# A change to a kernel

A Trainium2 kernel in raw Bass for eight cores. Each change is traced through the code before it is run; then its result is given, and at the end why.

## The inputs

From the reference program:

~~~python
kernel_name = 'mk_recurrent_d1_jaxref_1024_19e06c'
def setup_inputs(seed: int = 0):
    np.random.seed(seed)
    _w = jnp.asarray
    def _L0_attn_setup():
        import jax, jax.numpy as jnp
        import numpy as np
        EMBED_DIM = 1024
        NUM_HEADS = 16
        CONTEXT = 250
        MAX_PERIOD = 10000.0
        HEAD_DIM = EMBED_DIM // NUM_HEADS
        def _apply_rope(q, k):
            B, H, T, D = q.shape
            ds = jnp.arange(D // 2, dtype=jnp.float32)
            freqs = jnp.exp(ds * (-np.log(MAX_PERIOD) * 2.0 / D))
            ts = jnp.arange(T, dtype=jnp.float32)
            ang = ts[:, None] * freqs[None, :]
            cos = jnp.cos(ang)
            sin = jnp.sin(ang)
            def rot(x):
                xr = x.reshape(B, H, T, D // 2, 2)
                xa, xb = (xr[..., 0], xr[..., 1])
                ya = xa * cos - xb * sin
                yb = xa * sin + xb * cos
                return jnp.stack([ya, yb], axis=-1).reshape(B, H, T, D)
            return (rot(q), rot(k))
        key = jax.random.key(seed)
        k1, k2, k3 = jax.random.split(key, 3)
        B, T = (2, 2048)
        query = jax.random.normal(k1, (B, T, EMBED_DIM), jnp.float32)
        in_proj_w = jax.random.normal(k2, (3 * EMBED_DIM, EMBED_DIM), jnp.float32) * EMBED_DIM ** (-0.5)
        out_proj_w = jax.random.normal(k3, (EMBED_DIM, EMBED_DIM), jnp.float32) * EMBED_DIM ** (-0.5)
        return {'query': query, 'in_proj_w': in_proj_w, 'out_proj_w': out_proj_w}
    _L0_attn_in = _L0_attn_setup()
    def _L0_ffn_setup():
        import jax, jax.numpy as jnp
        import numpy as np
        import math
        D_IN = 1024
        FEATURES = (4096, 4096, 1024)
        BATCH, SEQ = (8, 2048)
        def _conn_dense(kernel_bool, x):
            w = jnp.where(kernel_bool, jnp.float32(1.0), jnp.float32(-1.0))
            return x @ w
        key = jax.random.key(seed)
        kx, kk0, kk1, kk2 = jax.random.split(key, 4)
        x = jax.random.normal(kx, (BATCH, SEQ, D_IN), dtype=jnp.float32)
        k0 = jax.random.randint(kk0, (2 * D_IN, FEATURES[0]), 0, 2).astype(jnp.bool_)
        k1 = jax.random.randint(kk1, (FEATURES[0], FEATURES[1]), 0, 2).astype(jnp.bool_)
        k2 = jax.random.randint(kk2, (FEATURES[1], FEATURES[2]), 0, 2).astype(jnp.bool_)
        s0 = jnp.asarray(1.0 / math.sqrt(2 * D_IN), dtype=jnp.float32)
        s1 = jnp.asarray(1.0 / math.sqrt(FEATURES[0]), dtype=jnp.float32)
        s2 = jnp.asarray(1.0 / math.sqrt(FEATURES[1]), dtype=jnp.float32)
        return {'x': x, 'k0': k0, 'k1': k1, 'k2': k2, 's0': s0, 's1': s1, 's2': s2}
    _L0_ffn_in = _L0_ffn_setup()
    _d = {
        "L0_attn_query": _L0_attn_in["query"],
        "L0_attn_in_proj_w": _L0_attn_in["in_proj_w"],
        "L0_attn_out_proj_w": _L0_attn_in["out_proj_w"],
        "L0_ffn_k0": _L0_ffn_in["k0"],
        "L0_ffn_k1": _L0_ffn_in["k1"],
        "L0_ffn_k2": _L0_ffn_in["k2"],
        "L0_ffn_s0": _L0_ffn_in["s0"],
        "L0_ffn_s1": _L0_ffn_in["s1"],
        "L0_ffn_s2": _L0_ffn_in["s2"],
    }
    _x0 = _d["L0_attn_query"]
    _d["L0_attn_query"] = jax.random.normal(jax.random.fold_in(jax.random.key(seed), 1), (8, 2048, 1024), dtype=_x0.dtype)
    del _x0
    return _d
~~~

## The kernel

This version passes the check below. Parts that the changes do not touch are left out, as marked.

~~~python
import numpy as np
import ml_dtypes
import concourse.bass as bass
import concourse.mybir as mybir
from concourse.bass_utils import run_bass_kernel_spmd
F32 = mybir.dt.float32
F16 = mybir.dt.float16
BF16 = mybir.dt.bfloat16
F8 = mybir.dt.float8e4
U8 = mybir.dt.uint8
U16 = mybir.dt.uint16
U32 = mybir.dt.uint32
AF = mybir.ActivationFunctionType
ALU = mybir.AluOpType
T_SEQ = 2048
DM = 1024
NB = 4
# ... lines 18 to 24 stand in the diff
LEFT = {1: "a11", 2: "a12", 3: "s4", 4: "a22", 5: "a21", 6: "s2", 7: "s3"}
BANK = {1: 0, 2: 0, 6: 1, 7: 1, 4: 1, 5: 2, 3: 2}
RAW = {1: 0, 2: 2, 3: 3}
TSUM = {5: 0, 6: 1, 7: 2, 4: 3}
# ... lines 29 to 41 left out
def build_nc():
# ... lines 43 to 57 left out
    dw2 = nc.dram_tensor("w2s", [4, 2, 128, 4096], U8, kind="Internal")
    dwb = nc.dram_tensor("wps", [16, 128, 2048], BF16, kind="Internal")
    def sbuf(name, shape, dtype):
        return nc.alloc_sbuf_tensor(name, shape, dtype)
    def at(name, shape, dtype, base, off):
        return nc.alloc_sbuf_tensor_at(name, shape, dtype, offset=nc.lookup_mloc(base).addr + off)
# ... lines 64 to 70 stand in the diff
    vv = [sbuf(f"v{i}", [128, 1024], BF16) for i in range(6)]
    att = sbuf("att", [128, 24 * 1024], U8)
    xb = sbuf("xb", [128, 1024], F32)
    xr = sbuf("xr", [128, 1024], F16)
# ... lines 75 to 80 stand in the diff
    mng = sbuf("mng", [128, 8], F32)
    sums = sbuf("sums", [128, 8], F32)
    rec = sbuf("rec", [128, 8], F32)
    eps, fin, sg, sab = small[:, 0:1], small[:, 1:2], small[:, 2:5], small[:, 5:8]
    sc = small[:, 8:11]
    ident = at("ident", [128, 128], F16, s2[0], 0)
# ... lines 87 to 89 left out
    first = [at(f"first{i}", [128, 4096], U8, h2, i * 8192 + 4096) for i in range(4)]
    Tb = [at(f"T{i}", [128, 768], F32, att, i * 3072) for i in range(2)]
# ... lines 92 to 99 left out
    ps = [nc.alloc_psum_tensor(f"ps{i}", [128, 512], F32) for i in range(8)]
    def sem(name):
        return nc.alloc_semaphore(name)
# ... lines 103 to 119 left out
    s_w2b = sem("dma_w2_T4_store")
    s_Q = [sem(f"dma_Q{i}") for i in range(4)]
    s_ob = [sem(f"dma_ob{i}") for i in range(4)]
    s_out = [sem(f"dma_out{i}") for i in range(4)]
# ... lines 124 to 129 stand in the diff
    p_v = sem("pe_v")
    p_sc = sem("pe_scores")
    p_av = sem("pe_av")
    p_xT = sem("pe_xT")
    p_op = sem("pe_outproj")
    a_f0 = sem("act_f0")
    a_s1 = sem("act_s1")
    a_c11 = sem("act_c11")
    a_r22 = sem("act_c22")
    a_r21 = sem("act_c21")
    a_r12 = sem("act_c12")
# ... lines 141 to 143 left out
    a_av = sem("act_av")
# ... lines 145 to 147 left out
    a_t2 = sem("act_T2")
    a_t4 = sem("act_T4")
    a_t2w = sem("act_w2_T2")
    a_t4w = sem("act_w2_T4")
    d_s2 = sem("dve_s2")
    d_s3 = sem("dve_s3")
    d_c22 = sem("dve_c22")
    d_c21 = sem("dve_c21")
    d_c12 = sem("dve_c12")
    v_h1 = sem("dve_h1_sums")
# ... lines 158 to 163 left out
    v_conv = sem("dve_conv")
# ... lines 165 to 167 left out
    v_t1 = sem("dve_T1")
    v_t3 = sem("dve_T3")
    v_y = sem("dve_block0_B21")
    v_c11 = sem("dve_block0_B11")
    v_c22 = sem("dve_block0_B22")
# ... lines 173 to 186 left out
        swmask += [2 * i + 1, 2 * i]
    def wg(b, g):
        return 10 * b + g
    def wg2(b, c):
# ... lines 191 to 196 stand in the diff
    ring_loads = [0] * 8
    def ring_add(key, slot):
        ring_loads[slot] += 1
        ring[key] = (slot, ring_loads[slot])
# ... lines 201 to 206 left out
    K2_SLOT = {(0, 0): 0, (0, 1): 1, (1, 0): 2, (2, 0): 3, (1, 1): 4, (2, 1): 5, (3, 0): 6, (3, 1): 7}
    for (qi, i), slot in K2_SLOT.items():
        ring_add(("k2", qi, i), slot)
    ring_seq = []
# ... lines 211 to 219 stand in the diff
    for n, key in enumerate(ring_seq):
        ring_add(key, n % 8)
    def ring_wait(e, key):
        slot, count = ring[key]
        e.wait_ge(s_F[slot], 16 * count)
    def ring_tile(key):
# ... lines 226 to 235 stand in the diff
                    conv_no[("f2", b, m, i)] = len(conv_no) + 1
    def wp_tile(kind, j):
        return j % 2 if kind == "qk" else 2 + j % 2
# ... lines 239 to 269 left out
    def x3_tile(g):
        return first[0] if g == 0 else ringP[g % 2]
    def x2_tile(g):
        return first[1] if g == 0 else ringP[2]
    def y_tile(g):
        return first[2] if g == 0 else ringP[3]
    def quad(h, name):
        return h[:, QUAD[name] * 4096:(QUAD[name] + 1) * 4096]
# ... lines 278 to 284 left out
    def ring_key_free(key):
# ... lines 286 to 300 left out
        if kind == "k2":
# ... lines 302 to 304 left out
            if qi == 1:
                return [(p_w, f2_done(0, 1, 7)), (s_w2a, 16 * 2)]
            if qi == 2:
                return [(p_w, f2_done(0, 1, 4)), (s_w2b, 16 * 2)]
            return [(p_w, f2_done(0, 1, 3))]
# ... lines 310 to 316 stand in the diff
        def _(e):
            held = {}
            def load(key, src):
                slot, _n = ring[key]
                for s, val in held.get(slot, []):
                    e.wait_ge(s, val)
                e.dma_start(ringF[slot][:], src).then_inc(s_F[slot], 16)
                held[slot] = ring_key_free(key)
            def load_seq(n):
                key = ring_seq[n]
                if key[0] == "d":
                    if key[1] == 1:
                        e.wait_ge(s_dst[key[2] % 4], 16 * 2)
                    load(key, dw0.ap()[key[2]])
                elif key[0] == "f1":
                    _k, b, g, m = key
                    if m in RAW:
                        load(key, dk1.ap()[g, RAW[m]])
                    else:
                        load(key, dw1.ap()[g, TSUM[m]])
                else:
                    _k, b, m, i = key
                    if m in RAW:
                        load(key, dk2.ap()[RAW[m], i])
                    else:
                        load(key, dw2.ap()[TSUM[m], i])
            def load_r(g, qi):
                load(("r", g, qi), dk1.ap()[g, qi])
            def prob_transpose(b, s):
                c, h = divmod(s, 2)
                e.wait_ge(v_p, 32 * b + 2 * s + 2)
                if 8 * b + c >= 2:
# ... lines 349 to 354 stand in the diff
                dst = xn[:].rearrange("p (c n) -> p c n", c=8)[:, :, j * 128:(j + 1) * 128]
                e.dma_start_transpose(dst, xr[:]).then_inc(s_xT, 16)
            def load_q(b, kind, j):
# ... lines 358 to 379 left out
            def load_tables(b):
                if b:
                    e.wait_ge(a_av, 8 * b)
                cols = slice(b * 512, (b + 1) * 512)
                e.dma_start(cosb[:], dcos.ap()[:, cols]).then_inc(s_tab, 16)
                e.dma_start(sinb[:], dsin.ap()[:, cols]).then_inc(s_tab, 16)
# ... lines 386 to 403 left out
            for b in range(NB):
                base = 78 * (b - 1)
                if b:
                    load_seq(base + 8)
                    load_seq(base + 9)
                    for r in range(8):
                        if r in (1, 2, 3, 5, 6, 7):
                            load_seq(base + 8 + [0, 2, 3, 4, 0, 5, 6, 7][r])
                        if b >= 2 and r < 6 or 4 <= r < 6:
                            load_q(b, "qk", r + 2)
                        if r == 5:
                            load_q(b, "v", 2)
# ... lines 416 to 426 stand in the diff
                        elif pos == 5 and g + 2 < 8:
                            load_r(g + 2, 1)
                        elif pos == 6 and g + 2 < 8:
                            load_r(g + 2, 2)
                        elif pos == 0 and 1 <= g < 7:
# ... lines 432 to 462 left out
            for n in range(8):
                tt, fh = out_tile(NB - 1, n)
                e.wait_ge(v_out, 8 * (NB - 1) + n + 1)
                rows = slice((NB - 1) * 512 + tt * 128, (NB - 1) * 512 + (tt + 1) * 128)
                e.dma_start(dout.ap()[rows, fh * 512:fh * 512 + 512], ob[n % 4][:]).then_inc(s_fin[n % 4], 16)
            for i in range(4):
                e.wait_ge(s_out[i], 16 * 2 * (NB - 1))
                e.wait_ge(s_fin[i], 16 * 2)
        @block.gpsimd
        def _(e):
# ... lines 473 to 629 left out
        def _(e):
            bank_free = {}
            def wait_bank(bk):
                if bk in bank_free:
                    e.wait_ge(*bank_free[bk])
            def ln_transposes(t):
# ... lines 636 to 639 left out
                src = xr0 if t % 2 else xr
                for c in range(8):
                    ins = e.transpose(ps[bk][:].bitcast(F16)[:, c * 128:(c + 1) * 128],
# ... lines 643 to 645 left out
            def f0_unit(b, g, u):
# ... lines 647 to 652 left out
                else:
                    key = ("d", b, g)
                    ring_wait(e, key)
                w = ring_tile(key)[:].bitcast(F8)
                for kc in range(8):
                    col = (u * 8 + kc) * 128
                    ins = e.matmul(ps[bk][:], w[:, col:col + 128], xn[:, kc * 512:kc * 512 + 512],
                                   start=kc == 0, stop=kc == 7)
                ins.then_inc(p_f0, 1)
# ... lines 662 to 671 left out
            def qk_unit(b, g, isk):
# ... lines 673 to 676 left out
                for kc in range(8):
                    col = (isk * 8 + kc) * 128
                    ins = e.matmul(ps[bk][:], w[:, col:col + 128], xn[:, kc * 512:kc * 512 + 512],
                                   start=kc == 0, stop=kc == 7)
                ins.then_inc(p_qk, 1)
                bank_free[bk] = (v_rope, 16 * b + 2 * g + isk + 1)
            def v_unit(b, g):
# ... lines 684 to 688 left out
                for kc in range(8):
                    w = ringP[wp_tile("v", 2 * half + kc // 4)][:].bitcast(BF16)
                    ins = e.matmul(ps[bk][:], xn[:, kc * 512 + tt * 128:kc * 512 + tt * 128 + 128],
                                   w[:, kc % 4 * 512:kc % 4 * 512 + 512], start=kc == 0, stop=kc == 7)
                ins.then_inc(p_v, 1)
                bank_free[bk] = (a_v, 8 * b + g + 1)
            def scores(b, s):
                c = s // 2
                e.wait_ge(v_rope, 16 * b + 2 * c + 2)
                for j in range(2):
                    i = 2 * (s % 2) + j
# ... lines 700 to 706 stand in the diff
                                       qT[o:o + 64, c * 512 + i * 128:c * 512 + i * 128 + 128],
                                       kT[o:o + 64, c * 768 + i * 128 + f:c * 768 + i * 128 + 384],
                                       start=True, stop=True)
                        ins.then_inc(p_sc, 1)
                        bank_free[bk] = (v_ttr, 2 * n + hh + 1)
            def attend(b, c):
                if c == 0:
# ... lines 714 to 720 stand in the diff
                        kt = 4 * b + i - 2 + o // 128
# ... lines 722 to 748 stand in the diff
                if g == 0:
                    if m == 1:
                        e.wait_ge(a_f0, 32 * b + 30)
                    if m == 6:
                        e.wait_ge(v_h1, 8 * b + 8)
                if m == 2:
                    e.wait_ge(a_s1, w_no + 1)
                elif m == 7:
                    e.wait_ge(d_s2, w_no + 1)
                elif m == 4:
                    e.wait_ge(d_s3, w_no + 1)
                elif m == 3:
                    e.wait_ge(d_c22, w_no + 1)
                w = w[:].bitcast(F8)
                a = quad(h1, LEFT[m])
                fresh = m in (1, 6, 5)
                for fc in range(2):
                    for kc in range(16):
                        col = (fc * 16 + kc) * 128
                        ins = e.matmul(ps[bk][:, fc * 256:fc * 256 + 256], w[:, col:col + 128],
                                       a[:, kc * 256:kc * 256 + 256],
                                       start=fresh and fc == 0 and kc == 0, stop=fc == 1 and kc == 15,
                                       skip_group_check=True)
                ins.then_inc(p_w, 1)
                if m == 2:
                    bank_free[0] = (a_c11, w_no + 1)
                elif m == 4:
                    bank_free[1] = (d_c21, w_no + 1)
                elif m == 3:
                    bank_free[2] = (d_c12, w_no + 1)
            def product2(b, c, m):
                w_no = wg2(b, c)
# ... lines 781 to 794 stand in the diff
                elif m == 7:
                    e.wait_ge(d_s2, w_no + 1)
                elif m == 4:
                    e.wait_ge(d_s3, w_no + 1)
                elif m == 3:
                    e.wait_ge(d_c22, w_no + 1)
                a = quad(h2, LEFT[m]) if m in (1, 2, 4, 5) else quad(h1, {6: "a12", 7: "a11", 3: "a22"}[m])
                fresh = m in (1, 6, 5)
                for kc in range(16):
# ... lines 804 to 815 left out
                    else:
                        key = ("f2", b, m, i)
                        if kc % 8 == 0 and c == 0:
                            if m in RAW:
                                e.wait_ge(v_conv, conv_no[key])
                            else:
                                ring_wait(e, key)
                        w = ring_tile(key)[:].bitcast(F8)
                    ins = e.matmul(ps[bk][:], a[:, kc * 256 + c * 128:kc * 256 + c * 128 + 128],
                                   w[:, kc % 8 * 512:kc % 8 * 512 + 512], start=fresh and kc == 0, stop=kc == 15,
                                   skip_group_check=True)
                ins.then_inc(p_w, 1)
# ... lines 828 to 833 left out
            def outproj(b, n):
                tt, fh = out_tile(b, n)
                bk = 6 + n % 2
                if n == 0:
                    e.wait_ge(a_av, 8 * b + 8)
# ... lines 839 to 841 left out
                for c in range(8):
                    w = ringP[WO_TILE[2 * fh + c // 4]][:].bitcast(BF16)
                    ins = e.matmul(ps[bk][:], qT[:, c * 512 + tt * 128:c * 512 + tt * 128 + 128],
                                   w[:, c % 4 * 512:c % 4 * 512 + 512], start=c == 0, stop=c == 7)
                ins.then_inc(p_op, 1)
# ... lines 847 to 851 left out
            for b in range(NB):
# ... lines 853 to 863 left out
                for t in range(56):
                    g, pos = divmod(t, 7)
                    if t % 3 == 0 and t // 3 < 16:
# ... lines 867 to 873 stand in the diff
                    product2(b, k % 2, F2_ORDERS[b][k // 2])
        @block.scalar
        def _(e):
            def ln_inv(t):
# ... lines 878 to 881 left out
                e.activation(lnst[:, o + 15:o + 16], lnst[:, o + 14:o + 15], AF.Exp, scale=-0.5).then_inc(a_inv, 1)
            def ln_evict(t):
                e.wait_ge(p_xT, t + 1)
                dst = xn[:].rearrange("p (c n) -> p c n", c=8)[:, :, t * 128:(t + 1) * 128]
                src = ps[7 - t % 2][:].bitcast(F16).rearrange("p (c n) -> p c n", c=8)
                e.copy(dst, src).then_inc(a_xT, 1)
            def cast(b, n):
# ... lines 889 to 900 left out
                e.copy(ringP[t][:].bitcast(BF16), stage[n % 4][:]).then_inc(a_cast, 1)
            def f0_evict(b, g, u):
# ... lines 903 to 905 left out
                dst = h1[:, 0:16384].rearrange("p (kh th kc n) -> p kh th kc n", kh=2, th=2, kc=16)[:, kh, :, 2 * g + fc]
                e.activation(dst, ps[k % 3][:].rearrange("p (th n) -> p th n", th=2), AF.Relu,
                             scale=sg[:, 0:1]).then_inc(a_f0, 1)
            def exps(b, s, j):
# ... lines 910 to 914 left out
                for hh in range(2):
                    e.wait_ge(v_ttr, 2 * n + hh + 1)
                    dst = Pb[s % 2][:, (2 * j + hh) * 384 + f:(2 * j + hh) * 384 + 384]
                    src = Tb[n % 2][:, hh * 384 + f:hh * 384 + 384]
                    col = 2 * (n % 4) + hh
                    e.activation(dst, src, AF.Exp, bias=mng[:, col:col + 1], scale=-1.0,
# ... lines 921 to 929 stand in the diff
                if m == 1:
                    e.wait_ge(p_w, f1_done(b, g, 1))
                    if w_no >= 2:
                        e.wait_ge(a_r21, w_no - 1)
                    e.copy(s1[par][:], ps[0][:]).then_inc(a_s1, 1)
                elif m == 2:
                    e.wait_ge(p_w, f1_done(b, g, 2))
                    e.activation(h2_part("a11", g), ps[0][:], AF.Relu, scale=sg[:, 1:2]).then_inc(a_c11, 1)
                elif m == 5:
                    e.wait_ge(d_c22, w_no + 1)
                    e.activation(h2_part("a22", g), s3[par][:], AF.Relu, scale=sg[:, 1:2]).then_inc(a_r22, 1)
                elif m == 4:
                    e.wait_ge(d_c21, w_no + 1)
                    e.activation(h2_part("a21", g), s1[par][:], AF.Relu, scale=sg[:, 1:2]).then_inc(a_r21, 1)
                elif m == 3:
                    e.wait_ge(d_c12, w_no + 1)
                    e.activation(h2_part("a12", g), s2[par][:], AF.Relu, scale=sg[:, 1:2]).then_inc(a_r12, 1)
            def t_cast(g, which, half):
                cols = slice(half * 2048, half * 2048 + 2048)
                if which == 2:
                    t, s, bias, scale = x2_tile(g), a_t2, 3.0, -2.0
                else:
                    t, s, bias, scale = ring_tile(("r", g, 2)), a_t4, -4.0, 2.0
# ... lines 953 to 955 left out
            def silu(b, m, c, src):
# ... lines 957 to 961 left out
                e.activation(gb[n % 2][:], src, AF.Silu, scale=fin[:]).then_inc(s, 1)
            def w2_cast(which, i):
                if which == 2:
                    w, s, bias, scale = quad(h1, "s4")[:, i * 2048:(i + 1) * 2048].bitcast(U8), a_t2w, 3.0, -2.0
                else:
                    w, s, bias, scale = ring_tile(("k2", 2, i))[:], a_t4w, -4.0, 2.0
                e.wait_ge(v_x4w, i + 1)
                e.activation(w.bitcast(F8), w, AF.Copy, bias=bias, scale=scale, saturate=False).then_inc(s, 1)
# ... lines 970 to 976 left out
            for b in range(NB):
                done = 0
                for kind, r, j in phase_a():
                    if kind == "f":
                        f0_evict(b, j // 4, j % 4)
                    if kind == "v":
                        e.wait_ge(p_v, 8 * b + j + 1)
                        half, tt = divmod(j, 4)
                        e.copy(vv[(4 * b + tt) % 6][:, half * 512:half * 512 + 512],
                               ps[5 + j % 2][:]).then_inc(a_v, 1)
                    if done < min(WP_CASTS[r], 12 if b == 0 else KEPT0 if b == 1 else 0) and (r >= 0 or j >= 4):
                        cast(b, done)
                        done += 1
                if b == 0:
# ... lines 991 to 997 stand in the diff
                    if s < 16 and r < 2:
                        exps(b, s, r)
                    if t % 6 == 3 and t >= 9:
# ... lines 1001 to 1004 left out
                    if b == 0 and g < 8:
                        if pos < 2:
                            t_cast(g, 4, pos)
                        elif g + 1 < 8:
                            if pos in (4, 5):
                                t_cast(g + 1, 2, pos - 4)
                for k in range(14):
                    m, c = F2_ORDERS[b][k // 2], k % 2
                    w_no = wg2(b, c)
# ... lines 1014 to 1019 stand in the diff
                        silu(b, 2, c, ps[3 * c][:])
                    elif m == 7:
                        e.wait_ge(d_c22, w_no + 1)
                        silu(b, 7, c, s3[c][:])
                    elif m == 4:
                        e.wait_ge(d_c21, w_no + 1)
                        silu(b, 4, c, s1[c][:])
                    elif m == 3:
                        e.wait_ge(d_c12, w_no + 1)
# ... lines 1029 to 1032 left out
        def _(e):
            own = 0
            def mark(ins):
                nonlocal own
                ins.then_inc(v_own, 1)
# ... lines 1038 to 1049 left out
            def ln_norm(t, buf):
                o = 16 * (t % 2)
                e.wait_ge(a_inv, t + 1)
                dst = xr
                if t < 4:
                    if t >= 2:
                        e.wait_ge(p_xT, t - 1)
                    if t % 2:
                        dst = xr0
# ... lines 1059 to 1064 left out
            def diff(dst, plus2, minus, done):
                mark(e.tensor_tensor(dst.bitcast(U16), plus2.bitcast(U16), minus.bitcast(U16), op=ALU.subtract))
                settle()
                e.tensor_scalar(dst.bitcast(U32), dst.bitcast(U32), 6, None,
                                op0=ALU.logical_shift_left).then_inc(done, 1)
# ... lines 1070 to 1082 left out
            def conv(key):
                if key not in conv_no:
                    return
                ring_wait(e, key)
                w = ring_tile(key)[:].bitcast(U32)
                signs(w, w, v_conv)
            def wsum(g, q):
# ... lines 1090 to 1121 left out
                elif q == 3:
                    ring_wait(e, ("r", g, 2))
# ... lines 1124 to 1127 left out
                    if g >= 2:
                        e.wait_ge(p_w, f1_done(0, g - 1, 2))
                    signs(y.bitcast(U32), r[2].bitcast(U32), v_y)
                    e.wait_ge(v_y, g + 1)
# ... lines 1132 to 1135 left out
                elif q == 5:
# ... lines 1137 to 1139 left out
                    else:
                        e.wait_ge(v_t1, g + 1)
# ... lines 1142 to 1144 left out
            def rope(b, g, isk):
                n = 16 * b + 2 * g + isk
                dst = kT[:, g * 768 + 256:g * 768 + 768] if isk else qT[:, g * 512:(g + 1) * 512]
                bank = ps[3 + isk]
# ... lines 1149 to 1157 left out
                e.tensor_add(dst, tr[:], sw[:]).then_inc(v_rope, 1)
            def h1_sums(b, g):
                cols = slice(g * 512, (g + 1) * 512)
                a11, a21, a12, a22, t2, t3, t4 = [quad(h1, n)[:, cols]
                                                  for n in ("a11", "a21", "a12", "a22", "s2", "s3", "s4")]
                e.wait_ge(a_f0, 32 * b + 4 * g + 4)
                if b == 1 and g == 0:
                    e.wait_ge(s_w2, 16 * 4)
                mark(e.tensor_sub(t3, a11, a21))
                settle()
                mark(e.tensor_add(a21, a21, a22))
                settle()
                mark(e.tensor_sub(t2, a21, a11))
# ... lines 1171 to 1190 stand in the diff
                    settle()
                    e.tensor_add(a21[:, cols], a21[:, cols], a22[:, cols]).then_inc(v_h2, 1)
# ... lines 1193 to 1201 stand in the diff
                if m == 6:
                    e.wait_ge(a_s1, w_no + 1)
                    if w_no >= 2:
                        e.wait_ge(a_r12, w_no - 1)
                    e.tensor_add(s2[par][:], s1[par][:], ps[bk + 1][:]).then_inc(d_s2, 1)
                elif m == 7:
                    if w_no >= 2:
                        e.wait_ge(a_r22, w_no - 1)
                    e.tensor_add(s3[par][:], s1[par][:], ps[bk + 1][:]).then_inc(d_s3, 1)
                elif m == 5:
                    e.wait_ge(d_s3, w_no + 1)
                    e.tensor_sub(s3[par][:], s3[par][:], ps[bk + 2][:]).then_inc(d_c22, 1)
                elif m == 4:
                    e.tensor_add(s1[par][:], s1[par][:], ps[bk + 1][:]).then_inc(d_c21, 1)
                elif m == 3:
                    e.tensor_sub(s2[par][:], s2[par][:], ps[bk + 2][:]).then_inc(d_c12, 1)
            def rowmax(b, s, j):
                i = 2 * (s % 2) + j
                n = 32 * b + 2 * s + j
                f = first_col(b, i)
                if n >= 2:
                    e.wait_ge(a_exp, 2 * n - 2)
# ... lines 1224 to 1230 stand in the diff
                i = 2 * (s % 2) + j
                n = 32 * b + 2 * s + j
                f = first_col(b, i)
                e.wait_ge(a_exp, 2 * n + 2)
                cc = slice(2 * (n % 4), 2 * (n % 4) + 2)
                mark(e.reciprocal(rec[:, cc], sums[:, cc]))
                settle()
                for hh in range(2):
                    pr = Pb[s % 2][:, (2 * j + hh) * 384 + f:(2 * j + hh) * 384 + 384]
                    col = 2 * (n % 4) + hh
                    ins = e.tensor_scalar_mul(pr, pr, rec[:, col:col + 1])
                ins.then_inc(v_p, 1)
            def finish(b, n):
# ... lines 1244 to 1247 left out
                e.tensor_mul(gb[n % 2][:], gb[n % 2][:], ps[6 + n % 2][:]).then_inc(v_mul, 1)
# ... lines 1249 to 1251 left out
            def w2_raw(qi, i, area, m):
                e.wait_ge(p_w, f1_done(0, 7, m))
                ring_wait(e, ("k2", qi, i))
# ... lines 1255 to 1257 left out
            def w2_t1(i):
                r11, r12 = ring_tile(("k2", 0, i))[:], ring_tile(("k2", 1, i))[:]
                ring_wait(e, ("k2", 1, i))
# ... lines 1261 to 1264 left out
                e.wait_ge(p_w, f1_done(0, 7, 7))
                e.tensor_scalar(quad(h1, "s3")[:, i * 2048:(i + 1) * 2048].bitcast(U32), r11.bitcast(U32), 6, None,
                                op0=ALU.logical_shift_left).then_inc(v_t1w, 1)
            def w2_x(i):
                r11, r12, r21, r22 = [ring_tile(("k2", qi, i))[:] for qi in range(4)]
                x2 = quad(h1, "s4")[:, i * 2048:(i + 1) * 2048]
                ring_wait(e, ("k2", 3, i))
                e.wait_ge(p_w, f1_done(0, 7, 3))
# ... lines 1273 to 1300 left out
            e.tensor_scalar_mul(sg[:, 1:2], sg[:, 1:2], H2_SCALE).then_inc(v_scal, 1)
            conv0(0)
            for b in range(NB):
# ... lines 1304 to 1307 left out
                for r in range(8):
# ... lines 1309 to 1313 left out
                    rope(b, r, 1)
                    if b == 0 and r >= 5:
                        for q in {5: (1,), 6: (2,), 7: (5, 3)}[r]:
# ... lines 1317 to 1322 stand in the diff
                else:
                    for i in range(4):
# ... lines 1325 to 1331 stand in the diff
                    s, r = divmod(t, 3)
                    if s < 16:
                        if r < 2:
                            rowmax(b, s, r)
                        if r > 0:
                            scale_p(b, s, r - 1)
                    if b == 0:
                        if t < 2:
# ... lines 1340 to 1347 stand in the diff
                    for j in range(4):
                        n = 4 * (b + 1) + j
                        if b + 1 < NB and t == LN_SLOT[j]:
                            ln_stat(n, xb, s_x, 16 * (n - 3))
                        if b + 1 < NB and t == LN_SLOT[j] + 2:
# ... lines 1353 to 1359 left out
                    if b == 0 and t == 52:
                        w2_raw(0, 0, "s2", 6)
                        w2_raw(0, 1, "s2", 6).then_inc(v_b2, 1)
                    if b == 0 and t == 54:
                        w2_raw(2, 0, "a21", 5).then_inc(v_b2, 1)
# ... lines 1365 to 1371 stand in the diff
                    w2_x(0)
                    w2_x(1)
# ... lines 1374 to 1389 stand in the diff
                        combine(b, w_no, m, 3 * c, f2_done(b, c, m))
                    if m in OUTPUT_OF:
                        finish(b, 2 * OUTPUTS[b].index(OUTPUT_OF[m]) + c)
                    if b and k % 2 == 0 and k >= 4 and k + 4 < 14 and F2_ORDERS[b][k // 2 + 2] in RAW:
# ... lines 1394 to 1441 left out
~~~

## The check

Each version is built for the chip and then run in the instruction-level simulator with its race detector on. The run must end, and the outputs must be finite and agree with the reference within bounds. A version can fail by a data race, a semaphore race, a deadlock, NaN or inf, wrong values, a read of memory that it has not written, or a refusal by the build. The simulator fills memory that was never written with NaN and refuses most reads of bytes that still belong to an earlier tile.

## Change 1, to the kernel above

~~~diff
--- before.py
+++ after.py
@@ -18,7 +18,10 @@
 NEG_BIG = -1.0e30
 H2_SCALE = 2.0 ** -10
 F1_ORDER = [1, 6, 2, 7, 5, 4, 3]
-F2_ORDERS = [[1, 2, 5, 6, 7, 4, 3]] * (NB - 1) + [[1, 5, 6, 7, 4, 3, 2]]
+FT_ORDER = [1, 2, 6, 7, 4, 5, 3]
+FT_OUT = {2: "c11", 4: "c21", 5: "c22", 3: "c12"}
+QUAD_OF = {"c11": "a11", "c21": "a21", "c22": "a22", "c12": "a12"}
+F2_ORDERS = [[1, 2, 5, 6, 7, 4, 3]] + [[1, 5, 2, 6, 7, 4, 3]] * (NB - 2) + [[1, 5, 6, 7, 4, 3, 2]]
 OUTPUTS = [["c11", "c22", "c21", "c12"]] * (NB - 1) + [["c22", "c21", "c12", "c11"]]
 OUTPUT_OF = {2: "c11", 7: "c22", 4: "c21", 3: "c12"}
 QUAD = dict(a11=0, a21=1, a12=2, a22=3, s2=4, s3=5, s4=6)
@@ -64,7 +67,8 @@
     xn = sbuf("xn", [128, 8 * 512], F16)
     h1 = sbuf("h1", [128, 7 * 4096], F16)
     h2 = sbuf("h2", [128, 4 * 4096], F16)
-    ringF = [sbuf(f"ringF{i}", [128, 4096], U8) for i in range(8)]
+    ringA = sbuf("ringA", [128, 8 * 4096], U8)
+    ringF = [at(f"ringF{i}", [128, 4096], U8, ringA, i * 4096) for i in range(8)]
     ringP = [sbuf(f"ringP{i}", [128, 4096], U8) for i in range(4)]
     qT = sbuf("qT", [128, 8 * 512], BF16)
     kT = sbuf("kT", [128, 8 * 768], BF16)
@@ -75,6 +79,9 @@
     s1 = [sbuf(f"s1_{i}", [128, 512], F32) for i in range(2)]
     s2 = [sbuf(f"s2_{i}", [128, 512], F32) for i in range(2)]
     s3 = [sbuf(f"s3_{i}", [128, 512], F32) for i in range(2)]
+    s1h = [at(f"s1h_{i}", [128, 512], F16, s1[i], 0) for i in range(2)]
+    s2h = [at(f"s2h_{i}", [128, 512], F16, s2[i], 0) for i in range(2)]
+    s3h = [at(f"s3h_{i}", [128, 512], F16, s3[i], 0) for i in range(2)]
     mask = sbuf("mask", [128, 384], F32)
     small = sbuf("small", [128, 11], F32)
     lnst = sbuf("lnst", [128, 2 * 16], F32)
@@ -124,6 +131,7 @@
     s_fin = [sem(f"dma_last_out{i}") for i in range(4)]
     s_pt = [[sem(f"dma_probT{i}_{h}") for h in range(2)] for i in range(2)]
     s_xT = sem("dma_xT")
+    s_hT = {q: [sem(f"dma_h2T_{q}_{c}") for c in range(2)] for q in ("c11", "c21", "c22", "c12")}
     p_f0 = sem("pe_f0")
     p_w = sem("pe_product")
     p_qk = sem("pe_qk")
@@ -191,6 +199,22 @@
         return 10 * b + 8 + c
     def f1_done(b, g, m):
         return 7 * wg(b, g) + F1_ORDER.index(m) + 1
+    def ft_done(b, G, m, c):
+        return 70 * b + 14 * G + 2 * FT_ORDER.index(m) + c + 1
+    def ft_unit(t):
+        G, u = divmod(t, 14)
+        return G, FT_ORDER[u // 2], u % 2
+    def ft_bank(G, m, c):
+        return 2 * ((G + (m in (6, 7, 4))) % 2) + c
+    def av_bank(b, c):
+        if b == 0:
+            return 7
+        G, u = divmod(6 * c + 9, 14)
+        return ft_bank(G, 1 if 4 <= u < 10 else 6, 1)
+    def hT_done(b, G, q, c):
+        return s_hT[q][c], 16 * (4 * (b - 1) + G + 1)
+    def score_bank(b, j, hh):
+        return (4 if b else 3) + 2 * j + hh
     def f2_done(b, c, m):
         return 7 * wg2(b, 0) + 2 * F2_ORDERS[b].index(m) + c + 1
     ring = {}
@@ -211,9 +235,10 @@
     for b in range(1, NB):
         for g in range(8):
             ring_seq.append(("d", b, g))
-        for g in range(8):
-            for m in F1_ORDER:
-                ring_seq.append(("f1", b, g, m))
+        for G in range(4):
+            for m in FT_ORDER:
+                for i in range(2):
+                    ring_seq.append(("f1", b, 2 * G + i, m))
         for m in F2_ORDERS[b]:
             for i in range(2):
                 ring_seq.append(("f2", b, m, i))
@@ -226,10 +251,11 @@
         return ringF[ring[key][0]]
     conv_no = {}
     for b in range(1, NB):
-        for g in range(8):
-            for m in F1_ORDER:
+        for G in range(4):
+            for m in FT_ORDER:
                 if m in RAW:
-                    conv_no[("f1", b, g, m)] = len(conv_no) + 1
+                    for i in range(2):
+                        conv_no[("f1", b, 2 * G + i, m)] = len(conv_no) + 1
         for m in F2_ORDERS[b]:
             if m in RAW:
                 for i in range(2):
@@ -310,7 +336,8 @@
         if kind == "d":
             return [(p_f0, 32 * key[1] + 4 * key[2] + 4)]
         if kind == "f1":
-            return [(p_w, f1_done(*key[1:]))]
+            _k, b, g, m = key
+            return [(p_w, ft_done(b, g // 2, m, 1))]
         return [(p_w, f2_done(key[1], 1, key[2]))]
     with nc.Block() as block:
         @block.sync
@@ -349,6 +376,16 @@
                     e.wait_ge(p_av, 8 * b + c - 1)
                 dst = PT[c % 2][:, h * 1536:(h + 1) * 1536].rearrange("p (n t) -> p n t", n=12)
                 e.dma_start_transpose(dst, Pb[s % 2][:]).then_inc(s_pt[c % 2][h], 16)
+            def h2_transpose(b, t):
+                G, m, c = ft_unit(t)
+                if m not in FT_OUT:
+                    return
+                q = FT_OUT[m]
+                w_no = wg(b, 2 * G + c)
+                e.wait_ge({"c11": a_c11, "c21": a_r21, "c22": a_r22, "c12": a_r12}[q], w_no + 1)
+                src = {"c11": s3h, "c21": s1h, "c22": s3h, "c12": s2h}[q][c]
+                dst = quad(h2, QUAD_OF[q]).rearrange("p (k n) -> p k n", k=16)
+                e.dma_start_transpose(dst[:, 4 * G:4 * G + 4, c * 128:c * 128 + 128], src[:]).then_inc(s_hT[q][c], 16)
             def xn_transpose(t):
                 e.wait_ge(v_xn, t + 1)
                 j = t % 4
@@ -416,11 +453,14 @@
                             load_q(b, "v", 3)
                     for j in range(4):
                         load_q(b, "wo", j)
-                for t in range(57):
+                for t in range(58 if b else 57):
                     g, pos = divmod(t, 7)
                     if b:
-                        if t:
-                            load_seq(base + 15 + t)
+                        if t >= 2:
+                            h2_transpose(b, t - 2)
+                            if t % 2 == 0:
+                                load_seq(base + 14 + t)
+                                load_seq(base + 15 + t)
                     elif g < 8:
                         if pos == 1 and g + 2 < 8:
                             load_r(g + 2, 0)
@@ -700,7 +740,7 @@
                     n = 32 * b + 2 * s + j
                     f = first_col(b, i)
                     for hh in range(2):
-                        bk = 3 + 2 * j + hh
+                        bk = score_bank(b, j, hh)
                         wait_bank(bk)
                         o = hh * 64
                         ins = e.matmul(ps[bk][:, f:384],
@@ -714,7 +754,8 @@
                     e.wait_ge(a_v, 8 * b + 8)
                 for h in range(2):
                     e.wait_ge(*pt_done(b, 2 * c + h))
-                wait_bank(7)
+                bk = av_bank(b, c)
+                wait_bank(bk)
                 for i in range(4):
                     f = first_col(b, i)
                     for o in range(f, 384, 128):
@@ -722,27 +763,62 @@
                         for hh in range(2):
                             h = 2 * c + hh
                             blk = (i * 2 + hh) * 384 + o
-                            ins = e.matmul(ps[7][hh * 64:hh * 64 + 64, i * 128:(i + 1) * 128],
+                            ins = e.matmul(ps[bk][hh * 64:hh * 64 + 64, i * 128:(i + 1) * 128],
                                            vv[kt % 6][:, h * 64:h * 64 + 64],
                                            PT[c % 2][:, blk:blk + 128], start=o == f, stop=o == 256)
                 ins.then_inc(p_av, 1)
-                bank_free[7] = (a_av, 8 * b + c + 1)
-            def product(b, g, m):
+                bank_free[bk] = (a_av, 8 * b + c + 1)
+            def unit(b, t):
+                G, m, c = ft_unit(t)
+                w_no = wg(b, 2 * G + c)
+                bk = ft_bank(G, m, c)
+                fresh = m in (1, 6, 5)
+                if c == 0:
+                    for i in range(2):
+                        key = ("f1", b, 2 * G + i, m)
+                        if m in RAW:
+                            e.wait_ge(v_conv, conv_no[key])
+                        else:
+                            ring_wait(e, key)
+                if fresh:
+                    wait_bank(bk)
+                if G == 0 and c == 0:
+                    if m == 1:
+                        e.wait_ge(a_f0, 32 * b + 30)
+                    elif m == 2:
+                        e.wait_ge(a_f0, 32 * b + 32)
+                    elif m == 6:
+                        e.wait_ge(v_h1, 8 * b + 8)
+                if m == 2:
+                    e.wait_ge(a_s1, w_no + 1)
+                elif m == 7:
+                    e.wait_ge(d_s2, w_no + 1)
+                elif m == 4:
+                    e.wait_ge(d_s3, w_no + 1)
+                elif m == 3:
+                    e.wait_ge(d_c22, w_no + 1)
+                slot = ring[("f1", b, 2 * G, m)][0]
+                w = ringA[:, slot * 4096:slot * 4096 + 8192].bitcast(F8).rearrange("p (j k n) -> p j k n", j=4, k=16)
+                a = quad(h1, LEFT[m])
+                for kc in range(16):
+                    ins = e.matmul(ps[bk][:], a[:, kc * 256 + c * 128:kc * 256 + c * 128 + 128], w[:, :, kc, :],
+                                   start=fresh and kc == 0, stop=kc == 15, skip_group_check=True)
+                ins.then_inc(p_w, 1)
+                if m == 2:
+                    bank_free[bk] = (a_c11, w_no + 1)
+                elif m == 4:
+                    bank_free[bk] = (d_c21, w_no + 1)
+                elif m == 3:
+                    bank_free[bk] = (d_c12, w_no + 1)
+            def product(g, m):
+                b = 0
                 w_no = wg(b, g)
-                if b == 0:
-                    if m in (6, 4):
-                        e.wait_ge(a_t2 if m == 6 else a_t4, 2 * g + 2)
-                    else:
-                        e.wait_ge({1: v_c11, 2: v_y, 7: v_t3, 5: v_t1, 3: v_c22}[m], g + 1)
-                    w = {1: first[3] if g == 0 else ring_tile(("r", g, 0)), 2: y_tile(g), 3: ring_tile(("r", g, 3)),
-                         4: ring_tile(("r", g, 2)), 5: ring_tile(("r", g, 1)), 6: x2_tile(g), 7: x3_tile(g)}[m]
-                else:
-                    key = ("f1", b, g, m)
-                    if m in RAW:
-                        e.wait_ge(v_conv, conv_no[key])
-                    else:
-                        ring_wait(e, key)
-                    w = ring_tile(key)
+                if m in (6, 4):
+                    e.wait_ge(a_t2 if m == 6 else a_t4, 2 * g + 2)
+                else:
+                    e.wait_ge({1: v_c11, 2: v_y, 7: v_t3, 5: v_t1, 3: v_c22}[m], g + 1)
+                w = {1: first[3] if g == 0 else ring_tile(("r", g, 0)), 2: y_tile(g), 3: ring_tile(("r", g, 3)),
+                     4: ring_tile(("r", g, 2)), 5: ring_tile(("r", g, 1)), 6: x2_tile(g), 7: x3_tile(g)}[m]
                 bk = BANK[m]
                 if m in (1, 6, 5):
                     wait_bank(bk)
@@ -781,14 +857,16 @@
                 bk = 3 * c + BANK[m]
                 if m in (1, 6, 5):
                     wait_bank(bk)
+                if b and m in (1, 2, 4):
+                    e.wait_ge(*hT_done(b, 3, {1: "c11", 2: "c12", 4: "c22"}[m], c))
                 if c == 0:
-                    if m == 1:
+                    if b == 0 and m == 1:
                         e.wait_ge(a_c11, wg(b, 7) + 1)
-                    elif m == 2:
+                    elif b == 0 and m == 2:
                         e.wait_ge(a_r12, wg(b, 7) + 1)
-                    elif m == 4:
+                    elif b == 0 and m == 4:
                         e.wait_ge(a_r22, wg(b, 7) + 1)
-                    else:
+                    elif m in (5, 6, 7, 3):
                         e.wait_ge(v_h2, 4 * b + {5: 1, 6: 2, 7: 3, 3: 4}[m])
                 if m == 2:
                     e.wait_ge(a_s1, w_no + 1)
@@ -867,7 +945,10 @@
                         scores(b, t // 3)
                     if t % 6 == 3 and t >= 9:
                         attend(b, (t - 9) // 6)
-                    product(b, g, F1_ORDER[pos])
+                    if b == 0:
+                        product(g, F1_ORDER[pos])
+                    else:
+                        unit(b, t)
                 for k in range(14):
                     for n in OP_BEFORE[b].get(k, []):
                         outproj(b, n)
@@ -921,9 +1002,32 @@
                                  accum_out=sums[:, col:col + 1]).then_inc(a_exp, 1)
             def av_evict(b, c):
                 e.wait_ge(p_av, 8 * b + c + 1)
-                e.copy(qT[:, c * 512:(c + 1) * 512], ps[7][:]).then_inc(a_av, 1)
+                e.copy(qT[:, c * 512:(c + 1) * 512], ps[av_bank(b, c)][:]).then_inc(a_av, 1)
             def h2_part(name, g):
                 return quad(h2, name)[:, g * 512:(g + 1) * 512]
+            def ft_evict(b, t):
+                G, m, c = ft_unit(t)
+                w_no = wg(b, 2 * G + c)
+                if m == 1:
+                    e.wait_ge(p_w, ft_done(b, G, 1, c))
+                    e.wait_ge(a_r21, w_no - 1)
+                    if G:
+                        e.wait_ge(*hT_done(b, G - 1, "c21", c))
+                    e.copy(s1[c][:], ps[ft_bank(G, 1, c)][:]).then_inc(a_s1, 1)
+                elif m == 2:
+                    e.wait_ge(p_w, ft_done(b, G, 2, c))
+                    if G:
+                        e.wait_ge(*hT_done(b, G - 1, "c22", c))
+                    e.activation(s3h[c][:], ps[ft_bank(G, 2, c)][:], AF.Relu, scale=sg[:, 1:2]).then_inc(a_c11, 1)
+                elif m == 4:
+                    e.wait_ge(d_c21, w_no + 1)
+                    e.activation(s1h[c][:], s1[c][:], AF.Relu, scale=sg[:, 1:2]).then_inc(a_r21, 1)
+                elif m == 5:
+                    e.wait_ge(d_c22, w_no + 1)
+                    e.activation(s3h[c][:], s3[c][:], AF.Relu, scale=sg[:, 1:2]).then_inc(a_r22, 1)
+                elif m == 3:
+                    e.wait_ge(d_c12, w_no + 1)
+                    e.activation(s2h[c][:], s2[c][:], AF.Relu, scale=sg[:, 1:2]).then_inc(a_r12, 1)
             def f1_evict(b, g, m):
                 w_no = wg(b, g)
                 par = w_no % 2
@@ -991,7 +1095,9 @@
                     t_cast(0, 2, 0)
                     t_cast(0, 2, 1)
                 for t in range(57):
-                    if t:
+                    if t and b:
+                        ft_evict(b, t - 1)
+                    elif t:
                         f1_evict(b, (t - 1) // 7, F1_ORDER[(t - 1) % 7])
                     g, pos = divmod(t, 7)
                     s, r = divmod(t, 3)
@@ -1014,6 +1120,8 @@
                     if m == 1:
                         e.wait_ge(p_w, f2_done(b, c, 1))
                         e.wait_ge(a_r21, w_no - 1)
+                        if b:
+                            e.wait_ge(*hT_done(b, 3, "c21", c))
                         e.copy(s1[c][:], ps[3 * c][:]).then_inc(a_s1, 1)
                     elif m == 2:
                         e.wait_ge(p_w, f2_done(b, c, 2))
@@ -1171,20 +1279,28 @@
                 settle()
                 e.tensor_sub(t4, t2, a12).then_inc(v_h1, 1)
             def h2_sums(part, b):
-                cols = slice(0, 7 * 512) if part < 3 else slice(7 * 512, 4096)
+                n = 6 if b else 7
+                cols = slice(0, n * 512) if part < 3 else slice(n * 512, 4096)
                 a11, a21, a12, a22 = [quad(h2, n) for n in ("a11", "a21", "a12", "a22")]
                 t2, t3, t4 = [quad(h1, n) for n in ("a12", "a11", "a22")]
-                for s in (a_c11, a_r21, a_r22):
-                    e.wait_ge(s, wg(b, 6 + part // 3) + 1)
+                def done(m):
+                    return ft_done(b, 3, m, 1) if b else f1_done(b, 7, m)
+                if b == 0:
+                    for s in (a_c11, a_r21, a_r22):
+                        e.wait_ge(s, wg(b, 6 + part // 3) + 1)
+                else:
+                    for q in ("c11", "c21", "c22"):
+                        for c in range(2):
+                            e.wait_ge(*hT_done(b, 2 + part // 3, q, c))
                 if part == 0:
-                    e.wait_ge(p_w, f1_done(b, 7, 1))
+                    e.wait_ge(p_w, done(1))
                     mark(e.tensor_sub(t3[:, cols], a11[:, cols], a21[:, cols]))
                 elif part == 1:
                     settle()
                     mark(e.tensor_add(a21[:, cols], a21[:, cols], a22[:, cols]))
                 elif part == 2:
                     settle()
-                    e.wait_ge(p_w, f1_done(b, 7, 2))
+                    e.wait_ge(p_w, done(2))
                     mark(e.tensor_sub(t2[:, cols], a21[:, cols], a11[:, cols]))
                 else:
                     mark(e.tensor_sub(t3[:, cols], a11[:, cols], a21[:, cols]))
@@ -1193,9 +1309,22 @@
                     e.wait_ge(v_h2, 4 * b + 1)
                     e.tensor_sub(t2[:, cols], a21[:, cols], a11[:, cols]).then_inc(v_h2, 2)
                     e.wait_ge(v_h2, 4 * b + 3)
-                    e.wait_ge(a_r12, wg(b, 7) + 1)
-                    e.wait_ge(p_w, f1_done(b, 7, 4))
+                    if b == 0:
+                        e.wait_ge(a_r12, wg(b, 7) + 1)
+                    else:
+                        for c in range(2):
+                            e.wait_ge(*hT_done(b, 3, "c12", c))
+                    e.wait_ge(p_w, done(4))
                     e.tensor_sub(t4, t2, a12).then_inc(v_h2, 1)
+            def ft_combine(b, t):
+                G, m, c = ft_unit(t)
+                if m in (6, 7, 4, 5, 3):
+                    if m == 6 and G:
+                        e.wait_ge(*hT_done(b, G - 1, "c12", c))
+                    elif m == 7:
+                        e.wait_ge(*hT_done(b, G, "c11", c))
+                    bank = ft_bank(G, m, c)
+                    combine(b, wg(b, 2 * G + c), m, bank - {6: 1, 7: 1, 4: 1, 5: 2, 3: 2}[m], ft_done(b, G, m, c))
             def combine(b, w_no, m, bk, done):
                 par = w_no % 2
                 e.wait_ge(p_w, done)
@@ -1224,7 +1353,8 @@
                 for hh in range(2):
                     e.wait_ge(p_sc, 2 * n + hh + 1)
                     col = 2 * (n % 4) + hh
-                    e.tensor_tensor_reduce(Tb[n % 2][:, hh * 384 + f:hh * 384 + 384], ps[3 + 2 * j + hh][:, f:384],
+                    e.tensor_tensor_reduce(Tb[n % 2][:, hh * 384 + f:hh * 384 + 384],
+                                           ps[score_bank(b, j, hh)][:, f:384],
                                            mask[:, f:384], scale=-0.125, scalar=3.0e38, op0=ALU.add,
                                            op1=ALU.min, accum_out=mng[:, col:col + 1]).then_inc(v_ttr, 1)
             def scale_p(b, s, j):
@@ -1317,6 +1447,7 @@
                             wsum(0, q)
                 if b:
                     conv(("f1", b, 0, 1))
+                    conv(("f1", b, 1, 1))
                 h1_sums(b, 7)
                 if b == 0:
                     e.wait_ge(s_mask, 16)
@@ -1325,7 +1456,9 @@
                         e.wait_ge(s_out[i], 16 * 2 * b)
                 for t in range(56):
                     g, pos = divmod(t, 7)
-                    if t:
+                    if t and b:
+                        ft_combine(b, t - 1)
+                    elif t:
                         pg, pm = (t - 1) // 7, F1_ORDER[(t - 1) % 7]
                         if pm in (6, 7, 5, 4, 3):
                             combine(b, wg(b, pg), pm, 0, f1_done(b, pg, pm))
@@ -1340,8 +1473,9 @@
                             wsum(0, 4 + 2 * t)
                         if g + 1 < 8 and pos:
                             wsum(g + 1, pos)
-                    elif t < 55:
-                        conv(("f1", b, (t + 1) // 7, F1_ORDER[(t + 1) % 7]))
+                    elif t < 54:
+                        G, m, _c = ft_unit(t + 2 - t % 2)
+                        conv(("f1", b, 2 * G + t % 2, m))
                     if b and t == 54:
                         for i in range(2):
                             conv(("f2", b, 1, i))
@@ -1365,7 +1499,10 @@
                         w2_t1(0)
                     if b == 0 and t == 55:
                         w2_t1(1)
-                combine(b, wg(b, 7), 3, 0, f1_done(b, 7, 3))
+                if b == 0:
+                    combine(b, wg(b, 7), 3, 0, f1_done(b, 7, 3))
+                else:
+                    ft_combine(b, 55)
                 if b == 0:
                     w2_raw(2, 1, "a21", 5).then_inc(v_b2, 1)
                     h2_sums(3, b)
@@ -1374,16 +1511,20 @@
                     w2_t3(0)
                     w2_t3(1)
                 else:
-                    if F2_ORDERS[b][1] == 2:
+                    h2_sums(3, b)
+                    if 2 in F2_ORDERS[b][:3]:
                         for i in range(2):
                             conv(("f2", b, 2, i))
-                    h2_sums(3, b)
                 for k in range(14):
                     m, c = F2_ORDERS[b][k // 2], k % 2
                     w_no = wg2(b, c)
                     if m == 6:
+                        if b:
+                            e.wait_ge(*hT_done(b, 3, "c12", c))
                         combine(b, w_no, 6, 3 * c, f2_done(b, c, 6))
                     elif m == 7:
+                        if b:
+                            e.wait_ge(*hT_done(b, 3, "c22", c))
                         combine(b, w_no, 7, 3 * c, f2_done(b, c, 7))
                         combine(b, w_no, 5, 3 * c, f2_done(b, c, 5))
                     elif m in (4, 3):
~~~

### Trace

1. Hunks in order.
- Constants: `FT_ORDER`, `FT_OUT`, `QUAD_OF`; `F2_ORDERS` for b=1,2 becomes 1,5,2,6,7,4,3.
- `ringA` takes the ring's bytes; `ringF[i]` become views. `s1h/s2h/s3h` are F16 tensors over the bytes of s1/s2/s3. `s_hT` adds eight semaphores.
- Helpers `ft_done`, `ft_unit`, `ft_bank`, `av_bank`, `hT_done`, `score_bank`.
- `ring_seq`, `conv_no` and the f1 free rule go in (G, m, i) order.
- Sync: `h2_transpose`, loads in pairs on even t, range 58.
- PE: scores on banks 4-7 for b>0, attend on `av_bank`, new `unit`, `product` kept for b=0, new waits in `product2`.
- ACT: `av_evict`, `ft_evict`, m=1 wait. DVE: `h2_sums` split 6/8, `ft_combine`, conv schedule, `h2_sums(3)` before the m=2 conv.

2. Do the two tiles of `ringA[:, slot * 4096:slot * 4096 + 8192]` always lie side by side? Each block has 8+56+14=78 entries. f1 starts at n=8 for b=1 (slot 0), n=86 for b=2 (slot 6), n=164 for b=3 (slot 4). Starts are even and pairs step by two, so the slot is 0, 2, 4 or 6; 6*4096+8192=32768 is exactly the end. No wrap.

3. Load indices. Before the loop base+8..15 are loaded. Then t=2 loads base+16,17 and t=56 base+70,71, as before. At t=2 the slots held f1 entries 0 and 1, freed by `ft_done(b, 0, 1, 1)`, the count after unit 1. In general iteration t waits for unit t-1, the same distance as before.

4. Conversions. Before the loop both tiles of unit pair 0. At t=0, `ft_unit(2)` gives m=2, i=0; t=1 gives i=1; t=52,53 serve unit 54 (m=3). The tile wanted at t was loaded at sync iteration t-4. The `v_conv` order is (G, RAW m, i), equal to `conv_no`. For f2: m=1 at t=54; b=1,2 then convert m=2 after `h2_sums(3)` (base+68,69, loaded at sync t=54); m=3 at k=8. For b=3, `2 in F2_ORDERS[b][:3]` is false, and k=6, 8 convert 3, 2. All match.

5. Matmul shapes. Old stationary columns were `(fc*16+kc)*128`, so a tile is (fc, kc, n). Two tiles as (j=4, k=16, n=128) give a moving operand of 4x128=512 columns, the TensorE limit and one PSUM bank. Stationary is F16 tokens and moving is F8, the pairing `product2` has. Output is [128 tokens, 512 features], feature G*512+j*128+n.

6. Transpose placement. Source [128, 512] F16 goes to `dst[:, 4 * G:4 * G + 4, c * 128:c * 128 + 128]`. Old h2 offset g*512+fc*256+token is k=2g+fc times 256, so k=4G+j with tokens c*128 onward. Correct. The dtype is two-byte, partitions 128, destination SBUF, and the issuing engine is sync. The Trainium skill's DMA page warns that transposes on different descriptor streams corrupt each other; `h2_transpose`, `prob_transpose` and `xn_transpose` all issue from sync, one stream.

7. PSUM banks. G=0: m=1,2,5,3 in banks 0/1, m=6,7,4 in 2/3; G=1 swaps. Could attend hit a live bank?
- t=9 (G0 u9): bank 1. m=2 c=1 ended at t=5, freed by `a_c11`; next m=5 at t=11.
- t=15 (G1 u1): bank 1, m=3 of G0 at t=13; next at 19.
- t=21: bank 3, next 25. t=27: bank 1, next 29. t=33: bank 1, next 39.
- t=39: bank 3, next 43. t=45: bank 1, next 47. t=51: bank 3, next 53.
Each next user is fresh and calls `wait_bank`, which now holds `a_av`. Partial sums of m=1 to 2, 6 to 4 and 5 to 3 are never interrupted in their bank, so the has_written bits stay right. Scores use 4-7, disjoint from 0-3, and `rowmax` reads the same `score_bank`.

8. Sharing s3. c11 sits in `s3h` after m=2; `ft_combine` m=7 overwrites s3 only after `hT_done(b, G, "c11", c)`. c22 then lands in `s3h`; the next m=2 waits `hT_done(b, G - 1, "c22", c)`. For s1, m=1 waits c21 of G-1. For s2, m=6 waits c12 of G-1. In `product2` the m=1, 6 and 7 writers wait G=3, which also covers G=0 of the next block. The in-place ACTIVATE reads byte 4i and writes byte 2i, never ahead of its read.

9. Semaphore counts. `w_no`=10b+2G+c; a middle case b=2, G=1, c=1 gives 23, and each of `a_s1`, `a_c11`, `d_*` increments c=0 then c=1, reaching 24. `par` equals c because 10b+2G is even. `combine` gets bank minus 1 or 2 and adds it back. `p_w`: 56 units end at 70b+56, where `f2_done` begins. One `s_hT` semaphore never has two DMAs in flight: the next source write waits for the previous transpose, directly or through m=7.

10. Early readers of h1. m=2 now precedes m=6, so it loses the cover of `v_h1`; the added `a_f0, 32 * b + 32` supplies a12. m=6 waits `v_h1` before sums and the modified a21 are read.

11. `h2_sums`. Six chunks of 512 are k=0..11, groups 0-2; part 3 takes G=3. Writes into h1 a11, a12 and a22 wait `done(1)`, `done(2)`, `done(4)`, the last readers by `LEFT`. t4 waits c12 for both c. In `product2`, 1, 2, 4 wait the transposed tokens of their own c, while 5, 6, 7, 3 wait `v_h2`. h2 being overwritten in block b follows PE units issued after `product2` of b-1, and MATMULs complete in order.

12. Cycles? DVE for unit 14G+6+c needs sync iteration 14G+4+c, which needs ACT for unit 14G+2+c and, on even iterations, PE unit 14G+3. ACT for unit 14G+2 needs sync 14G-2+c. DVE m=6 needs sync 14G+c. All point backwards. PE's attend at 6c+9 needs probabilities produced on DVE at 6c+5; sync's prob_transpose position is left out, but its load distance is unchanged. The last transposes come at t=56, 57, hence range 58.

13. Moving m=2 to k=4,5 in b=1,2 raises one further question: `OP_BEFORE` could place outproj 2, which reuses bank 6, before k=4, while finish 0 needs c11. That table is left out; nothing printed shows a cycle. Outputs still finish in the order c11, c22, c21, c12, agreeing with `OUTPUTS`.

14. Weighing. No printed line yields a fault. The riskiest new access is DVE's m=7 write of s3 over the c11 tile being transposed, closed by `e.wait_ge(*hT_done(b, G, "c11", c))`. Residual doubt lies in the unseen outproj schedule (deadlock) and the build's view of the four-dimensional moving operand. The forecast is a pass.

Verdict before the run: it passes the check (chance of passing: 73 in 100).

### Result

The version read memory that it had not written, or went out of bounds.

~~~text
RuntimeError: Attempt to read data for sbuf tensor ringA (id: 9) accessed memory that's potentially conflicting with
  - ringF0_43 (line 66, 
~~~

## Trying a fix

The message says that a read through `ringA` (id 9) met bytes held by `ringF0_43`, allocated at line 66, the return in `at`; the rest is cut. Change 1 makes `ringF` eight separate tensors over `ringA`. `load` writes `ringF[slot][:]`, but the matmul in `unit` reads `ringA[:, slot * 4096:slot * 4096 + 8192]`. Nothing writes through `ringA`, so slot 0, where block 1's f1 tiles start, still belongs to `ringF0`. The semaphores cannot cure that. Writer and reader must name one tensor, while the 512-column operand must span two tiles. Slices of `ringA` supply both for loads, `conv` and `ring_tile`; `ringF` tensors could serve only 256 columns per matmul. The pairs `s1`/`s1h`, `s2`/`s2h`, `s3`/`s3h` have no such slip: transposes read the half tensor just written, and the float32 tile is rewritten in full before it is read.

~~~diff
--- before.py
+++ after.py
@@ -69,5 +69,5 @@
     h2 = sbuf("h2", [128, 4 * 4096], F16)
     ringA = sbuf("ringA", [128, 8 * 4096], U8)
-    ringF = [at(f"ringF{i}", [128, 4096], U8, ringA, i * 4096) for i in range(8)]
+    ringF = [ringA[:, i * 4096:(i + 1) * 4096] for i in range(8)]
     ringP = [sbuf(f"ringP{i}", [128, 4096], U8) for i in range(4)]
     qT = sbuf("qT", [128, 8 * 512], BF16)
~~~

Every load, conversion and matmul now names `ringA`, so the refused read finds its own tensor's bytes. Addresses and the 32768-byte total stay as they were. `fin[:]` already indexes a slice again and `quad` results are already bitcast, so `[:]` and `bitcast` on a ring slice should build. The risks are a left-out line that passes a `ringF` entry as a base to `at`, and a fault in the unseen schedule that the early stop hid. A pass is likelier than not. Chance of passing: 70 in 100.

The patched version passed the check.

The run confirms the cause, and that slices take `[:]` and `bitcast`; it was not made on a chip. The patch only quiets the check: same bytes, same waits, nothing of the change given up and no order added. The forecast's "Every load, conversion and matmul now names `ringA`" goes too far: `outproj` reads `ringP[WO_TILE[2 * fh + c // 4]]`. Its worry about `at` concerned left-out lines.

## Why change 1 failed

The check's stated rule decides: most reads of bytes that still belong to an earlier tile are refused, as this matmul's was, even at the intended addresses. An overlay alone is allowed, as `ident` over `s2[0]` shows. Before the change each ring slot was its own tensor, written and read under one name. A chip would read the same addresses after the same waits (`v_conv` or `ring_wait`), so by the code only the checker objects.

The trace in hindsight. The deciding false statement is in step 1, and step 2 is true but stopped short. Step 2 asked whether "the two tiles of `ringA[:, slot * 4096:slot * 4096 + 8192]` always lie side by side" and closed on slot arithmetic alone. Step 1 had already called `ringF[i]` "views" of `ringA`. That was assumed from the addresses, while `at` returns `nc.alloc_sbuf_tensor_at(name, shape, dtype, ...)`, a tensor with its own name. Listing which printed lines write `ringA` under that name would have shown the fault before the run.

Step 14's "No printed line yields a fault" is therefore false, and it ranked the wrong access as riskiest. Its s3 write under `hT_done(b, G, "c11", c)` stands in the patched version too, as do the outproj schedule and the moving operand it doubted (the view `w` has four dimensions, the operand `w[:, :, kc, :]` three).

The banks of step 7 and the counts of step 9 stand, but step 7's "m=2 c=1 ended at t=5" is a slip: `FT_ORDER` puts that unit at t=3, which leaves the conclusion unchanged. Step 4 slips likewise: for odd t the tile wanted was loaded at sync iteration t-5, because loads go in pairs on even iterations.

To carry over. When a change lays separately allocated tensors over a new parent with `alloc_sbuf_tensor_at` and adds a read through the parent, check under which name those bytes were last written; use slices of the parent when both need access.
